# A change to a kernel

A Trainium2 kernel in Tile for eight cores. Each change is traced through the code before it is run; then its result is given, and at the end why.

## The inputs

From the reference program:

~~~python
kernel_name = 'mk_prb_d1_jaxref_r4_09bffb'
_drawn_inputs = setup_float32
def setup_float32(seed: int=0):
    np.random.seed(seed)
    _w = jnp.asarray
    def _L0_attn_setup():
        import jax, jax.numpy as jnp
        import numpy as np
        import math
        N_EMBD = 512
        N_HEADS = 16
        HEAD_DIM = N_EMBD // N_HEADS
        CTX = 512
        def alibi_bias(seq_len: int, n_heads: int) -> jnp.ndarray:
            i = jnp.arange(seq_len)[:, None]
            j = jnp.arange(seq_len)[None, :]
            pos = jnp.where(j <= i, (j - i).astype(jnp.float32), 0.0)
            slopes = 2.0 ** (-8.0 / jnp.arange(1, n_heads + 1, dtype=jnp.float32))
            return slopes[:, None, None] * pos[None, :, :]
        def causal_mask(seq_len: int) -> jnp.ndarray:
            i = jnp.arange(seq_len)[:, None]
            j = jnp.arange(seq_len)[None, :]
            return jnp.where(j > i, -jnp.inf, 0.0).astype(jnp.float32)
        key = jax.random.key(0)
        k_x, k_qkv, k_o = jax.random.split(key, 3)
        scale = 1.0 / math.sqrt(N_EMBD)
        x = jax.random.normal(k_x, (2, CTX, N_EMBD), dtype=jnp.float32)
        W_qkv = jax.random.normal(k_qkv, (N_EMBD, 3 * N_EMBD), dtype=jnp.float32) * scale
        W_o = jax.random.normal(k_o, (N_EMBD, N_EMBD), dtype=jnp.float32) * scale
        return {'x': x, 'W_qkv': W_qkv, 'W_o': W_o}
    _L0_attn_in = _L0_attn_setup()
    def _L0_ffn_setup():
        import jax, jax.numpy as jnp
        import numpy as np
        B, S, H, E = (4, 512, 512, 8)
        key = jax.random.key(0)
        k_x, k_wg, k_w, k_b = jax.random.split(key, 4)
        x = jax.random.normal(k_x, (B, S, H), dtype=jnp.float32)
        wg = jax.random.normal(k_wg, (H, E), dtype=jnp.float32) * (1.0 / np.sqrt(H))
        W = jax.random.normal(k_w, (E, H, H), dtype=jnp.float32) * (1.0 / np.sqrt(H))
        b = jax.random.normal(k_b, (E, H), dtype=jnp.float32) * 0.01
        return {'x': x, 'wg': wg, 'W': W, 'b': b}
    _L0_ffn_in = _L0_ffn_setup()
    _d = {'L0_attn_x': _L0_attn_in['x'], 'L0_attn_W_qkv': _L0_attn_in['W_qkv'], 'L0_attn_W_o': _L0_attn_in['W_o'], 'L0_ffn_wg': _L0_ffn_in['wg'], 'L0_ffn_W': _L0_ffn_in['W'], 'L0_ffn_b': _L0_ffn_in['b']}
    _x0 = _d['L0_attn_x']
    _d['L0_attn_x'] = jax.random.normal(jax.random.fold_in(jax.random.key(0), 1), (2, 2048, 512), dtype=_x0.dtype)
    del _x0
    return _d
def setup_float32(seed=0):
    import zlib
    import numpy as np
    out = dict(_drawn_inputs(seed))
    spreads = {}
    factors = {'L0_ffn_b': 8.0}
    for name, (base, spread) in spreads.items():
        noise = np.random.default_rng([zlib.crc32(name.encode()), seed]).standard_normal(out[name].shape)
        drawn = base * np.exp(spread * noise) if base else spread * noise
        out[name] = jnp.asarray(drawn.astype(out[name].dtype))
    for name, factor in factors.items():
        out[name] = (out[name] * factor).astype(out[name].dtype)
    return out
def setup_inputs():
    return {k: jnp.asarray(v).astype(jnp.bfloat16) for k, v in setup_float32(0).items()}
~~~

## The kernel

This version passes the check below. Parts that the changes do not touch are left out, as marked.

~~~python
import math
import ml_dtypes
import numpy as np
import concourse.bass as bass
import concourse.tile as tile
from concourse import mybir
dt = mybir.dt
BF, F32 = dt.bfloat16, dt.float32
AF = mybir.ActivationFunctionType
ALU = mybir.AluOpType
AX = mybir.AxisListType
G8 = [list(range(8))]
# ... lines 13 to 17 left out
def _pieces(v):
    out, r = [], np.float64(np.float32(v))
    for _ in range(3):
        p = np.float64(_bf(r).astype(np.float32))
        out.append(p)
# ... lines 23 to 43 left out
def kernel(tc: tile.TileContext, ins: dict, outs: list) -> None:
# ... lines 45 to 48 left out
    P = 128
# ... lines 50 to 66 left out
    from contextlib import ExitStack
    with ExitStack() as st:
        cst = st.enter_context(tc.sbuf_pool(name="cst", bufs=1))
        big = st.enter_context(tc.sbuf_pool(name="big", bufs=3))
        wk = st.enter_context(tc.sbuf_pool(name="wk", bufs=4))
        sm = st.enter_context(tc.sbuf_pool(name="sm", bufs=4))
        pp = st.enter_context(tc.sbuf_pool(name="pp", bufs=6))
        ps_s = st.enter_context(tc.psum_pool(name="ps_s", bufs=2))
        ps_a = st.enter_context(tc.psum_pool(name="ps_a", bufs=1))
        ps_o = st.enter_context(tc.psum_pool(name="ps_o", bufs=2))
# ... lines 77 to 79 left out
        b4 = (pidt // 4) * 4
        xl = cst.tile([P, 4, 512], BF, name="xl", tag="xl")
        xlv = x[bass.ds(pid // 4, 1), 0:512, :].rearrange("b (i p) d -> p (b i) d", p=P)
        xo = cst.tile([P, 4, 512], BF, name="xo")
        xv = x[bass.ds(pid // 4, 1), :, :].rearrange("b (g z j c) d -> j (b z) c g d", z=2, j=4, c=64)
        wq = cst.tile([P, 4, 3, P], BF, name="wq")
# ... lines 86 to 88 left out
        for s in range(3):
            nc.scalar.dma_start(out=wq[:, :, s, :], in_=wv[:, :, s, bass.ds((pida % 4) * P, P)])
        for z in range(2):
            nc.sync.dma_start(
                out=xo[64 * z : 64 * z + 64, 1, :],
                in_=xv[bass.ds(pid % 4, 1), z, :, 1, :].rearrange("a c d -> (a c) d"),
            )
        msk = cst.tile([P, 4], F32, name="msk")
        nc.scalar.dma_start(out=msk[:], in_=mkd[:, :])
        tab = [cst.tile([P, 2, 2048], BF, name=f"tab{i}") for i in range(2)]
        for i in range(2):
            (nc.vector if i % 2 else nc.gpsimd).memset(tab[i][:].bitcast(dt.uint32), 0)
        for i in range(2):
            for z in range(2):
                base = 64 * z + (32 if i % 2 == 0 else 0)
                nc.sync.dma_start(
                    out=tab[i][base : base + NR, :, :],
                    in_=tabs[bass.ds(pid % 4, 1), i, z, :, :, :].rearrange("a r s n -> (a r) s n"),
                )
        kst = cst.tile([P, 2, P], BF, name="kst")
        nc.scalar.dma_start(out=kst[:], in_=kdd[:, :, :])
        cau = cst.tile([P, P], BF, name="cau")
        nc.scalar.dma_start(out=cau[:], in_=czd[:, :])
        nc.sync.dma_start(out=xl[:, 2:4, :], in_=xlv[:, 2:4, :])
        for g in (2, 3, 0):
            for z in range(2):
                nc.sync.dma_start(
                    out=xo[64 * z : 64 * z + 64, g, :],
                    in_=xv[bass.ds(pid % 4, 1), z, :, g, :].rearrange("a c d -> (a c) d"),
                )
        ident = cst.tile([P, P], BF, name="ident")
        nc.gpsimd.memset(ident[:], 0.0)
        nc.gpsimd.affine_select(
            out=ident[:], in_=ident[:], compare_op=ALU.not_equal, fill=1.0,
            base=0, pattern=[[-1, P]], channel_multiplier=1,
        )
        wet = cst.tile([P, 4, 512], BF, name="wet", tag="xl")
        nc.sync.dma_start(out=wet[:], in_=we[0, :, :].rearrange("(t p) h -> p t h", p=P))
        wgt = cst.tile([P, 4, 8], BF, name="wgt")
        nc.sync.dma_start(out=wgt[:], in_=wg[:, :].rearrange("(k p) e -> p k e", p=P))
        ebt = cst.tile([P, 512], BF, name="ebt")
        nc.gpsimd.memset(ebt[:], 0.0)
        nc.sync.dma_start(out=ebt[0:8, :], in_=eb[:, :])
        wot = cst.tile([P, 4, 512], BF, name="wot")
        nc.sync.dma_start(out=wot[:], in_=wo[:, :].rearrange("(k p) o -> p k o", p=P))
        warm = sm.tile([P, 1], F32, name="warm", bufs=1)
        nc.gpsimd.memset(warm[:], 0.0)
        nc.scalar.activation(warm[:], warm[:], AF.Exp)
        nhalf = cst.tile([P, 4], F32, name="nhalf")
        nc.gpsimd.memset(nhalf[:], -0.5)
        def transpose4(src, dst, cp):
            pt = ps_o.tile([P, 4, P], BF, name="pt", tag="o")
            for k in range(4):
                nc.tensor.transpose(out=pt[:, k, :], in_=src[:, k * P : (k + 1) * P], identity=ident[:])
            cp(dst, pt[:])
        vcopy = lambda o, i: nc.vector.tensor_copy(o, i)
        scopy = lambda o, i: nc.scalar.copy(o, i)
        QT = [[cst.tile([P, 512], BF, name=f"q{g}{h}") for h in range(2)] for g in range(4)]
        KT = [[cst.tile([P, 512], BF, name=f"k{g}{h}") for h in range(2)] for g in range(4)]
        KD = [[cst.tile([P, 512], BF, name=f"kd{g}{h}") for h in range(2)] for g in range(4)]
        VT = [cst.tile([P, 4, 4, 33], BF, name=f"v{g}") for g in range(4)]
        for g in range(4):
            nc.gpsimd.memset(VT[g][:, :, :, 32:33], 1.0)
        xno = cst.tile([P, 4, 512], BF, name="xno")
        xoT = [cst.tile([P, 4, P], BF, name=f"xoT{g}") for g in range(4)]
        XL = [cst.tile([P, 4, 256], BF, name=f"XL{z}") for z in range(2)]
        XA = [None] + [big.tile([P, 8, 8, 64], BF, name=f"XA{g}", tag="b") for g in range(1, 4)]
        mv = cst.tile([P, 4, 2], F32, name="mv")
        rs = cst.tile([P, 4], F32, name="rs")
        mvl = cst.tile([P, 4, 2], F32, name="mvl")
        rsl = cst.tile([P, 4], F32, name="rsl")
        def stats(src, mv, rs, i):
            bs = sm.tile([P, 6], F32, name="bs")
            nc.vector.bn_stats(out=bs[:], in_=src[:, i, :])
            nc.vector.bn_aggr(out=mv[:, i, :], in_=bs[:])
            ve = sm.tile([P, 1], F32, name="ve")
            nc.vector.tensor_scalar_add(ve[:], mv[:, i, 1:2], 1e-5)
            nc.gpsimd.tensor_tensor(out=rs[:, i : i + 1], in0=ve[:], in1=nhalf[:, 0:1], op=ALU.pow)
        def apply(src, mv, rs, i, dst):
            nc.vector.tensor_scalar(
                out=dst, in0=src[:, i, :], scalar1=mv[:, i, 0:1], scalar2=rs[:, i : i + 1],
                op0=ALU.subtract, op1=ALU.mult,
            )
        def share_x(i):
            with tc.collective(replica_groups=G8, shared_outs=[XA[i][:]], sems=1) as cc:
                (recv,) = cc.sems
                inc = cc.remote_dma_broadcast_einops(
                    XA[i][:], xoT[i][:].rearrange("p k (z c) -> p (k z) c", z=2), remote_sem=recv,
                    repeat="R p k c -> S p k R c",
                )
                cc.wait_inc(recv, inc, acquire=[XA[i][:]])
        def qk_in(g, k, z):
            if g == 0:
                return XL[z][:, k, :]
            if z is None:
                return XA[g][:, 2 * k : 2 * k + 2, bass.ds(b4, 4), :].rearrange("p z r c -> p z (r c)")
        def v_in(g, k, i):
            z, h = i // 2, i % 2
# ... lines 187 to 218 stand in the diff
        class Attn:
            def __init__(self, t):
                self.t, self.g, self.c0 = t, t // 2, (t % 2) * 256
                others = [(m, h) for m in range(t) for h in range(2)]
                self.units = others[0:2] + [(t, 0), (t, 1)] + others[2:]
                self.P = {}
                self.acc = None
            def qk(self, n):
                m, half = self.units[n]
                diag = m == self.t
                g, c0 = self.g, self.c0
                S = ps_s.tile([P, 2, 512], F32, name="S")
                for j in range(2):
                    kb = 2 * m + j
                    parts = [(KT, 0, 256, j * 256)]
                    if diag:
                        parts = [(KD, 0, P, 0), (KT, P, P, P)] if j == 0 else [(KD, P, P, 256)]
                    for tb, q0, n_, c in parts:
                        for hh in range(2):
                            z = slice(64 * hh, 64 * hh + 64)
                            nc.tensor.matmul(
                                S[:, hh, c : c + n_],
                                tb[kb // 4][half][z, (kb % 4) * P : (kb % 4 + 1) * P],
                                QT[g][half][z, c0 + q0 : c0 + q0 + n_],
                                start=True, stop=True,
                            )
                w = 384 if diag else 512
                Pt = pp.tile([P, 2, 512], BF, name="Pt")
                nc.scalar.activation(Pt[:, :, 0:w], S[:, :, 0:w], AF.Exp)
                if diag:
                    dg = Pt[:].rearrange("p h (j c) -> p h j c", j=2)[:, :, :, 0:P]
                    nc.vector.tensor_tensor(
                        out=dg, in0=dg, in1=cau[:].unsqueeze(1).unsqueeze(1).to_broadcast([P, 2, 2, P]), op=ALU.min
                    )
                self.P[n] = Pt
            def pv(self, n):
                m, half = self.units[n]
                diag = m == self.t
                if self.acc is None:
                    self.acc = [ps_a.tile([P, 2, 4, 33], F32, name=f"acc{z}") for z in range(2)]
                    for z in range(2):
                        zs = slice(64 * z, 64 * z + 64)
                        nc.tensor.matmul(
                            self.acc[z][:], zer[zs, 0:P], zer[zs, :], start=True, stop=False, skip_group_check=True
                        )
                Pt = self.P.pop(n)
                for j in range(2):
                    kb = 2 * m + j
                    for hh in range(2):
                        head = half + 2 * hh
                        for qb in range(1 if diag and j else 0, 2):
                            c = 256 + (qb - 1) * P if diag and j else j * 256 + qb * P
                            for z in range(2):
                                zs = slice(64 * z, 64 * z + 64)
                                nc.tensor.matmul(
                                    self.acc[z][:, qb, head, :], Pt[zs, hh, c : c + P], VT[kb // 4][zs, kb % 4, head, :],
                                    start=False, stop=(n == len(self.units) - 1), skip_group_check=True,
                                )
            def norm(self):
                acc = self.acc
                o1 = wk.tile([P, 2, 4, 33], F32, name="o1", bufs=2)
                nc.vector.tensor_copy(o1[:], acc[1][:])
                o0 = wk.tile([P, 2, 4, 33], F32, name="o0", bufs=2)
# ... lines 282 to 288 stand in the diff
            def trans(self):
                pt = ps_o.tile([P, 2, P], BF, name="pty", tag="o")
                for qb in range(2):
                    nc.tensor.transpose(
                        out=pt[:, qb, :], in_=self.y[:, qb, :, :].rearrange("p h d -> p (h d)"), identity=ident[:]
                    )
                z = self.t % 2
                for d in range(2):
# ... lines 297 to 303 stand in the diff
        slot = cst.tile([P, 4], dt.int32, name="slot")
        ovi = cst.tile([P, 3], dt.int32, name="ovi")
        xsb = cst.tile([P, 11, 512], BF, name="xsb")
        xsd = nc.dram_tensor("xsd", [11 * P, 512], BF).ap()
        ysd = nc.dram_tensor("ysd", [11 * P, 512], BF).ap()
# ... lines 309 to 324 stand in the diff
        nc.gpsimd.memset(ones[:], 1.0)
        upr = cst.tile([P, P], BF, name="upr")
        nc.gpsimd.affine_select(
            out=upr[:], in_=ones[:], compare_op=ALU.is_gt, fill=0.0, base=0, pattern=[[1, P]], channel_multiplier=-1,
# ... lines 329 to 354 stand in the diff
                nc.vector.tensor_scalar_mul(lg[:, i, :], lg[:, i, :], rs[:, i : i + 1])
                nc.vector.max(out=mx[:, i, :], in_=lg[:, i, :])
                nc.vector.max_index(out=ix[:, i, :], in_max=mx[:, i, :], in_values=lg[:, i, :])
# ... lines 358 to 371 stand in the diff
                nc.tensor.matmul(
                    cum[:, i + 1 :, :], ones[:], oh[:, i : i + 1, :].to_broadcast([P, 3 - i, 8]),
                    start=False, stop=(i == 2),
                )
# ... lines 376 to 383 stand in the diff
            nc.vector.tensor_scalar(out=n8[:], in0=tot[:], scalar1=128.0, scalar2=None, op0=ALU.is_gt)
            for lim in (256.0, 384.0):
                nc.vector.scalar_tensor_tensor(
                    out=n8[:], in0=tot[:], scalar=lim, in1=n8[:], op0=ALU.is_gt, op1=ALU.add
                )
            nc.vector.tensor_copy(inc[:, 0:1], n8[:, 0:1])
            for e in range(1, 8):
                nc.vector.tensor_tensor(
                    out=inc[:, e : e + 1], in0=inc[:, e - 1 : e], in1=n8[:, e : e + 1], op=ALU.add
                )
            nc.vector.tensor_tensor(out=n8[:], in0=inc[:], in1=n8[:], op=ALU.subtract)
            nc.vector.tensor_tensor(
                out=m2[:], in0=oh[:], in1=n8[:].unsqueeze(1).to_broadcast([P, 4, 8]), op=ALU.mult
            )
            nc.vector.reduce_sum(out=xs[:], in_=m2[:], axis=AX.X)
            nc.vector.tensor_tensor(out=xs[:], in0=xs[:], in1=ixf[:], op=ALU.subtract)
            nc.vector.tensor_scalar(out=xs[:], in0=xs[:], scalar1=128.0, scalar2=896.0, op0=ALU.mult, op1=ALU.add)
            nc.vector.scalar_tensor_tensor(
                out=xs[:], in0=pos[:], scalar=128.0, in1=xs[:], op0=ALU.is_ge, op1=ALU.mult
            )
            nc.vector.tensor_tensor(out=xs[:], in0=xs[:], in1=pos[:], op=ALU.add)
            nc.vector.scalar_tensor_tensor(
                out=xs[:], in0=ixf[:], scalar=128.0, in1=xs[:], op0=ALU.mult, op1=ALU.add
            )
            nc.vector.tensor_copy(slot[:], xs[:])
            ov = nt("ov", [3, 8])
            ovs = nt("ovs", [3])
            nc.vector.tensor_tensor(
                out=ov[:], in0=inc[:].unsqueeze(1).to_broadcast([P, 3, 8]),
                in1=iota8[:, 0:3].unsqueeze(2).to_broadcast([P, 3, 8]), op=ALU.is_le,
            )
            nc.vector.reduce_sum(out=ovs[:], in_=ov[:], axis=AX.X)
            nc.vector.tensor_scalar(out=ovi[:], in0=ovs[:], scalar1=7.0, scalar2=None, op0=ALU.min)
            sc = []
            for i in range(4):
                d = nc.gpsimd.indirect_dma_start(
                    out=xsd[:, :], out_offset=bass.IndirectOffsetOnAxis(ap=slot[:, i : i + 1], axis=0),
                    in_=xno[:, i, :], in_offset=None,
                )
                for p in sc:
                    tc.declare_no_dep(d.ins, p.ins, reason="every token has a slot of its own")
                sc.append(d)
            for c in ((0, 4), (4, 8), (8, 11)):
                nc.sync.dma_start(
                    out=xsb[:, c[0] : c[1], :],
                    in_=xsd[c[0] * P : c[1] * P, :].rearrange("(s p) d -> p s d", p=P),
                )
            nc.vector.reduce_sum(out=ssum[:], in_=el[:], axis=AX.X)
            nc.vector.reciprocal(gate[:], ssum[:])
# ... lines 433 to 455 stand in the diff
        def combine():
            for i in range(4):
                yg = wk.tile([P, 512], BF, name="yg", bufs=2)
                nc.gpsimd.indirect_dma_start(
                    out=yg[:], out_offset=None, in_=ysd[:, :],
                    in_offset=bass.IndirectOffsetOnAxis(ap=slot[:, i : i + 1], axis=0),
                )
                nc.vector.scalar_tensor_tensor(
                    out=acc_m[:, i, :], in0=yg[:], scalar=gate[:, i : i + 1], in1=xo[:, i, :],
                    op0=ALU.mult, op1=ALU.add,
# ... lines 466 to 502 stand in the diff
            transpose4(xn[:], XL[i // 2][:, :, (i % 2) * P : (i % 2 + 1) * P], scopy)
# ... lines 504 to 521 stand in the diff
            ats[0].qk(0)
# ... lines 523 to 573 stand in the diff
                        a, n = seq[i + d]
                        a.qk(n)
# ... lines 576 to 596 stand in the diff
~~~

## The check

Each version is built for the chip and then run in the instruction-level simulator with its race detector on. The run must end, and the outputs must be finite and agree with the reference within bounds. A version can fail by a data race, a semaphore race, a deadlock, NaN or inf, wrong values, a read of memory that it has not written, or a refusal by the build. The simulator fills memory that was never written with NaN and refuses most reads of bytes that still belong to an earlier tile. Tile gives a tile its slot at its first write; tiles of one tag take their slots in the order in which the code first writes them, while other ready work may be reordered; a deadlock over slots is found when the kernel is built.

## Change 1, to the kernel above

~~~diff
--- before.py
+++ after.py
@@ -187,32 +187,33 @@
             if g == 0:
                 return XL[z][:, k, h * P : (h + 1) * P]
             return XA[g][:, 2 * k + z, bass.ds(b4 + 2 * h, 2), :].rearrange("p r c -> p (r c)")
-        def prep(g, z=None):
+        def prep(g, s, z=None):
             lo, n = (0, 512) if z is None else (256 * z, 256)
-            for s, dst in ((0, QT[g]), (1, KT[g])):
+            if s < 2:
+                dst = (QT, KT)[s][g]
                 ps = ps_o.tile([P, n], F32, name="pqk", tag="o")
                 for k in range(4):
                     nc.tensor.matmul(ps[:], wq[:, k, s, :], qk_in(g, k, z), start=(k == 0), stop=(k == 3))
-                    yield n
                 for h in range(2):
                     nc.vector.scalar_tensor_tensor(
                         out=dst[h][:, lo : lo + n], in0=ps[:], scalar=msk[:, 2 * s + h : 2 * s + h + 1],
                         in1=tab[h][:, s, g * 512 + lo : g * 512 + lo + n], op0=ALU.mult, op1=ALU.add,
                     )
-                    if s:
-                        (nc.vector if z == 0 else nc.gpsimd).tensor_tensor(
+                if s:
+                    for h in range(2):
+                        nc.vector.tensor_tensor(
                             out=KD[g][h][:, lo : lo + n].rearrange("p (a c) -> p a c", c=P),
                             in0=dst[h][:, lo : lo + n].rearrange("p (a c) -> p a c", c=P),
                             in1=kst[:, h : h + 1, :].to_broadcast([P, n // P, P]), op=ALU.add,
                         )
+                return
             ps = ps_o.tile([P, n // P, 4, 32], F32, name="pv", tag="o")
             for i in range(n // P):
                 for k in range(4):
                     nc.tensor.matmul(
                         ps[:, i, :, :], v_in(g, k, lo // P + i), wq[:, k, 2, :], start=(k == 0), stop=(k == 3)
                     )
-                yield 512
-            (vcopy if g > 1 else scopy)(VT[g][:, lo // P : (lo + n) // P, :, 0:32], ps[:])
+            (scopy if g == 0 else vcopy)(VT[g][:, lo // P : (lo + n) // P, :, 0:32], ps[:])
         zer = cst.tile([P, 264], BF, name="zer")
         nc.gpsimd.memset(zer[:], 0.0)
         yT = [cst.tile([P, 2, 4, 2, 64], BF, name=f"yT{g}") for g in range(4)]
@@ -282,7 +283,7 @@
                 nc.vector.tensor_tensor(out=o0[:], in0=acc[0][:], in1=o1[:], op=ALU.add)
                 rec = sm.tile([P, 2, 4, 1], F32, name="rec")
                 nc.vector.reciprocal(rec[:], o0[:, :, :, 32:33])
-                self.y = wk.tile([P, 2, 4, 32], BF, name="y")
+                self.y = wk.tile([P, 2, 4, 32], BF, name="y", bufs=2)
                 nc.vector.tensor_tensor(
                     out=self.y[:], in0=o0[:, :, :, 0:32], in1=rec[:].to_broadcast([P, 2, 4, 32]), op=ALU.mult
                 )
@@ -297,7 +298,7 @@
                     nc.vector.tensor_copy(
                         yT[self.g][:, d, :, z, :], pt[:].rearrange("p a (h c) -> p (a h) c", c=64)
                     )
-        Wall = cst.tile([P, 8, 2048], BF, name="Wall")
+        Wall = [cst.tile([P, 8, 512], BF, name=f"Wall{k}") for k in range(4)]
         wT = cst.tile([P, 4, 512], BF, name="wT")
         acc_m = cst.tile([P, 4, 512], F32, name="acc_m")
         gate = cst.tile([P, 4], F32, name="gate")
@@ -309,16 +310,17 @@
         zx = cst.tile([P, 512], BF, name="zx")
         nc.gpsimd.memset(zx[:], 0.0)
         combT = cst.tile([P, 512], BF, name="combT")
-        def share_w():
+        def share_w(k):
+            pt = ps_o.tile([P, 4, P], BF, name="pt", tag="o")
             for tt in range(4):
-                transpose4(wet[:, tt, :], wT[:, :, tt * P : (tt + 1) * P], scopy)
-                yield 512
-            with tc.collective(replica_groups=G8, shared_outs=[Wall[:]], sems=1, stream="w") as cc:
+                nc.tensor.transpose(out=pt[:, tt, :], in_=wet[:, tt, k * P : (k + 1) * P], identity=ident[:])
+            nc.vector.tensor_copy(wT[:, k, :], pt[:].rearrange("p a b -> p (a b)"))
+            with tc.collective(replica_groups=G8, shared_outs=[Wall[k][:]], sems=1) as cc:
                 (recv,) = cc.sems
                 inc = cc.remote_dma_broadcast_einops(
-                    Wall[:], wT[:].rearrange("p k o -> p (k o)"), remote_sem=recv, repeat="R p f -> S p R f"
-                )
-                cc.wait_inc(recv, inc, acquire=[Wall[:]])
+                    Wall[k][:], wT[:, k, :], remote_sem=recv, repeat="R p f -> S p R f"
+                )
+                cc.wait_inc(recv, inc, acquire=[Wall[k][:]])
         iota8 = cst.tile([P, 8], F32, name="iota8")
         nc.gpsimd.iota(iota8[:], pattern=[[1, 8]], base=0, channel_multiplier=0, allow_small_or_imprecise_dtypes=True)
         ones = cst.tile([P, P], BF, name="ones")
@@ -329,26 +331,24 @@
         )
         cb = cst.tile([P, 4, P], BF, name="cb")
         nc.gpsimd.memset(cb[:], 0.0)
-        def route():
+        nt = lambda n, sh, d=F32: sm.tile([P] + sh, d, name=n, bufs=1)
+        sgs, nmean, ixf, ssum = nt("sgs", [8]), nt("nmean", [4]), nt("ixf", [4]), nt("ssum", [4])
+        lg, mx, ix, el = nt("lg", [4, 8]), nt("mx", [4, 8]), nt("ix", [4, 8], dt.uint32), nt("el", [4, 8])
+        oh = nt("oh", [4, 8], BF)
+        xrs = [None] * 4
+        def route_t(i):
+            xrs[i] = wk.tile([P, 4, P], BF, name="xr", bufs=4)
+            transpose4(xo[:, i, :], xrs[i][:], vcopy)
+        def route_l():
             sg = ps_o.tile([P, 8], F32, name="sg", tag="o")
             for k in range(4):
                 nc.tensor.matmul(sg[:], ones[:], wgt[:, k, :], start=(k == 0), stop=(k == 3))
-            sgs = sm.tile([P, 8], F32, name="sgs", bufs=1)
             nc.vector.tensor_copy(sgs[:], sg[:])
-            nmean = sm.tile([P, 4], F32, name="nmean", bufs=1)
             nc.vector.tensor_scalar_mul(nmean[:], mv[:, :, 0], -1.0)
-            lg = sm.tile([P, 4, 8], F32, name="lg", bufs=1)
-            mx = sm.tile([P, 4, 8], F32, name="mx", bufs=1)
-            ix = sm.tile([P, 4, 8], dt.uint32, name="ix", bufs=1)
-            ixf = sm.tile([P, 4], F32, name="ixf", bufs=1)
-            ssum = sm.tile([P, 4], F32, name="ssum", bufs=1)
             for i in range(4):
-                xr = wk.tile([P, 4, P], BF, name="xr", bufs=2)
-                transpose4(xo[:, i, :], xr[:], vcopy)
-                yield 512
                 pl = ps_o.tile([P, 8], F32, name="pl", tag="o")
                 for k in range(4):
-                    nc.tensor.matmul(pl[:], xr[:, k, :], wgt[:, k, :], start=(k == 0), stop=(k == 3))
+                    nc.tensor.matmul(pl[:], xrs[i][:, k, :], wgt[:, k, :], start=(k == 0), stop=(k == 3))
                 nc.vector.scalar_tensor_tensor(
                     out=lg[:, i, :], in0=sgs[:], scalar=nmean[:, i : i + 1], in1=pl[:], op0=ALU.mult, op1=ALU.add
                 )
@@ -358,14 +358,13 @@
             nmx = sm.tile([P, 4, 1], F32, name="nmx", bufs=1)
             nc.vector.tensor_copy(ixf[:], ix[:, :, 0])
             nc.vector.tensor_copy(nmx[:], mx[:, :, 0:1])
-            oh = sm.tile([P, 4, 8], BF, name="oh", bufs=1)
             nc.vector.tensor_tensor(
                 out=oh[:], in0=iota8[:].unsqueeze(1).to_broadcast([P, 4, 8]),
                 in1=ixf[:].unsqueeze(2).to_broadcast([P, 4, 8]), op=ALU.is_equal,
             )
             nc.vector.tensor_tensor(out=lg[:], in0=lg[:], in1=nmx[:].to_broadcast([P, 4, 8]), op=ALU.subtract)
-            el = sm.tile([P, 4, 8], F32, name="el", bufs=1)
             nc.scalar.activation(el[:], lg[:], AF.Exp)
+        def route_c():
             cum = ps_o.tile([P, 4, 8], F32, name="cum", tag="o")
             nc.tensor.matmul(cum[:], upr[:], oh[:], start=True, stop=False)
             for i in range(3):
@@ -376,8 +375,6 @@
             tot = ps_o.tile([P, 8], F32, name="tot", tag="o")
             for i in range(4):
                 nc.tensor.matmul(tot[:], ones[:], oh[:, i, :], start=(i == 0), stop=(i == 3))
-            yield 128
-            nt = lambda n, sh: sm.tile([P] + sh, F32, name=n, bufs=1)
             n8, inc, m1, m2, pos, xs = nt("n8", [8]), nt("inc", [8]), nt("m1", [4, 8]), nt("m2", [4, 8]), nt("pos", [4]), nt("xs", [4])
             nc.vector.tensor_tensor(out=m1[:], in0=oh[:], in1=cum[:], op=ALU.mult)
             nc.vector.reduce_sum(out=pos[:], in_=m1[:], axis=AX.X)
@@ -433,23 +430,23 @@
             nc.vector.tensor_tensor(
                 out=cb[:, :, 0:8], in0=oh[:], in1=gate[:].unsqueeze(2).to_broadcast([P, 4, 8]), op=ALU.mult
             )
+        def route_b():
             for i in range(4):
                 pt = ps_o.tile([P, P], BF, name="ptc", tag="o")
                 nc.tensor.transpose(out=pt[:], in_=cb[:, i, :], identity=ident[:])
                 nc.vector.tensor_copy(combT[:, i * P : (i + 1) * P], pt[:])
-                yield 128
+        xts = [None] * 11
+        def expert_t(c):
+            xts[c] = wk.tile([P, 4, P], BF, name="xt", bufs=2)
+            transpose4(xsb[:, c, :], xts[c][:], vcopy)
         def expert(c):
-            xt = wk.tile([P, 4, P], BF, name="xt", bufs=2)
-            transpose4(xsb[:, c, :], xt[:], vcopy)
-            yield 512
+            xt = xts[c]
             if c >= 8:
                 oe = nc.tensor.value_load(ovi[0:1, c - 8 : c - 7], min_val=0, max_val=7)
             ps = ps_o.tile([P, 512], F32, name="pm", tag="o")
             for k in range(4):
-                ks = slice(k * 512, (k + 1) * 512)
-                w = Wall[:, c, ks] if c < 8 else Wall[:, bass.ds(oe, 1), ks].rearrange("p a f -> p (a f)")
+                w = Wall[k][:, c, :] if c < 8 else Wall[k][:, bass.ds(oe, 1), :].rearrange("p a f -> p (a f)")
                 nc.tensor.matmul(ps[:], xt[:, k, :], w, start=(k == 0), stop=(k == 3))
-                yield 512
             ys = wk.tile([P, 512], BF, name="ys", bufs=2)
             nc.vector.tensor_copy(ys[:], ps[:])
             nc.sync.dma_start(out=ysd[c * P : (c + 1) * P, :], in_=ys[:])
@@ -466,37 +463,44 @@
                 )
         ov = out[:, :, :].rearrange("b (g z j c) d -> g z c b j d", z=2, j=4, c=64)
         yrs = [None] * 4
-        def exchange(g):
-            yr = yrs[g] = wk.tile([P, 8, P], BF, name=f"yr{g}", bufs=1)
-            with tc.collective(replica_groups=G8, shared_outs=[yr[:]], sems=1) as cc:
+        def exchange(g, z=None):
+            if yrs[g] is None:
+                yrs[g] = wk.tile([P, 8, 2, 64], BF, name=f"yr{g}", bufs=1)
+                if z == 0:
+                    nc.vector.memset(yrs[g][:, :, 1, :], 0.0)
+            yr = yrs[g][:].rearrange("p r z c -> p r (z c)") if z is None else yrs[g][:, :, z, :]
+            src = yT[g][:].rearrange("p b j z c -> p (b j) (z c)")
+            if z is not None:
+                src = yT[g][:].rearrange("p b j z c -> p (b j) z c")[:, :, z, :]
+            with tc.collective(replica_groups=G8, shared_outs=[yr], sems=1) as cc:
                 (recv,) = cc.sems
-                inc = cc.remote_dma_broadcast_einops(
-                    yr[:], yT[g][:].rearrange("p b j z c -> p (b j) (z c)"), remote_sem=recv, rearrange="R p S f -> S p R f"
-                )
-                cc.wait_inc(recv, inc, acquire=[yr[:]])
-        def finish(g):
+                inc = cc.remote_dma_broadcast_einops(yr, src, remote_sem=recv, rearrange="R p S f -> S p R f")
+                cc.wait_inc(recv, inc, acquire=[yr])
+        def finish(g, z=None):
             yr = yrs[g]
+            zs = [0, 1] if z is None else [z]
+            ps_ = slice(64 * zs[0], 64 * zs[-1] + 64)
             ps = ps_o.tile([P, 512], F32, name="pwo", tag="o")
             nc.tensor.matmul(ps[:], combT[:, g * P : (g + 1) * P], ebt[:], start=True, stop=False)
             for q in range(4):
                 nc.tensor.matmul(
-                    ps[:], yr[:, bass.ds(b4 + q, 1), :].rearrange("p a c -> p (a c)"), wot[:, q, :],
+                    ps[:], yr[:, bass.ds(b4 + q, 1), :, :].rearrange("p a z c -> p (a z c)"), wot[:, q, :],
                     start=False, stop=(q == 3),
                 )
-                yield 512
-            og = wk.tile([P, 512], BF, name=f"og{g}", bufs=1)
-            nc.vector.tensor_tensor(out=og[:], in0=ps[:], in1=acc_m[:, g, :], op=ALU.add)
+            og = wk.tile([P, 512], BF, name="og", bufs=2)
+            nc.vector.tensor_tensor(out=og[ps_, :], in0=ps[ps_, :], in1=acc_m[ps_, g, :], op=ALU.add)
             oa = big.tile([P, 8, 512], BF, name="oa", tag="b")
-            with tc.collective(replica_groups=G8, shared_outs=[oa[:]], sems=1) as cc:
+            with tc.collective(replica_groups=G8, shared_outs=[oa[ps_, :, :]], sems=1) as cc:
                 (recv,) = cc.sems
-                inc = cc.remote_dma_broadcast_einops(oa[:], og[:], remote_sem=recv, repeat="R p f -> S p R f")
-                cc.wait_inc(recv, inc, acquire=[oa[:]])
+                inc = cc.remote_dma_broadcast_einops(
+                    oa[ps_, :, :], og[ps_, :], remote_sem=recv, repeat="R p f -> S p R f"
+                )
+                cc.wait_inc(recv, inc, acquire=[oa[ps_, :, :]])
             for b in range(2):
-                for z in range(2):
+                for zz in zs:
                     nc.sync.dma_start(
-                        out=ov[g, z, :, b, :, :], in_=oa[64 * z : 64 * z + 64, 4 * b : 4 * b + 4, :]
+                        out=ov[g, zz, :, b, :, :], in_=oa[64 * zz : 64 * zz + 64, 4 * b : 4 * b + 4, :]
                     )
-        done = set()
         def tr_local(i):
             xn = wk.tile([P, 512], BF, name="xnl", bufs=2)
             apply(xl, mvl, rsl, i, xn[:])
@@ -504,18 +508,17 @@
         def tr_own(i):
             apply(xo, mv, rs, i, xno[:, i, :])
             transpose4(xno[:, i, :], xoT[i][:], scopy)
-            if i:
-                share_x(i)
+            share_x(i)
         ats = [Attn(t) for t in range(8)]
         E = mybir.EngineType
-        with tc.manual_schedule(engines={E.PE, E.DVE, E.Activation, E.Pool}):
+        with tc.manual_schedule(engines={E.PE, E.DVE, E.Activation}):
             stats(xl, mvl, rsl, 0)
             stats(xl, mvl, rsl, 1)
             tr_local(0)
             tr_local(1)
             stats(xo, mv, rs, 1)
-            for _ in prep(0, 0):
-                pass
+            for s in range(3):
+                prep(0, s, 0)
             tr_own(1)
             stats(xl, mvl, rsl, 2)
             stats(xl, mvl, rsl, 3)
@@ -523,51 +526,42 @@
             ats[0].qk(1)
             tr_local(2)
             tr_local(3)
-            for _ in prep(0, 1):
-                pass
+            for i in (2, 3, 0):
+                stats(xo, mv, rs, i)
+            for s in range(3):
+                prep(0, s, 1)
             ats[0].pv(0)
             ats[0].pv(1)
+            tr_own(2)
             ats[0].norm()
-            stats(xo, mv, rs, 2)
-            tr_own(2)
-            ats[0].trans()
-        def chain():
-            yield from prep(1)
-            done.add("prep1")
-            yield from share_w()
-            for i in (3, 0):
-                stats(xo, mv, rs, i)
-                tr_own(i)
-                yield 512
-            nc.sync.dma_start(
-                out=xsd[:, :].rearrange("(s p) d -> p s d", p=P), in_=zx[:].unsqueeze(1).to_broadcast([P, 11, 512])
-            )
-            yield from prep(2)
-            done.add("prep2")
-            yield from route()
-            yield from prep(3)
-            done.add("prep3")
-            for c in range(11):
-                yield from expert(c)
-            combine()
-            yield 0
-            for g in range(3):
-                yield from finish(g)
-        work = chain()
-        rate = [2100, 2100, 2300, 2300, 1700, 1700, 1700, 1700]
-        debt = 0
-        def fill(cols, until=None):
-            nonlocal debt
-            debt += cols
-            while debt > 0 or (until and until not in done):
-                c = next(work, None)
-                if c is None:
-                    debt = 0
-                    break
-                debt -= c
+            apply(xo, mv, rs, 0, xno[:, 0, :])
+        nc.sync.dma_start(
+            out=xsd[:, :].rearrange("(s p) d -> p s d", p=P), in_=zx[:].unsqueeze(1).to_broadcast([P, 11, 512])
+        )
         seq = [(a, n) for a in ats[1:] for n in range(len(a.units))]
+        plan = {
+            0: [(ats[0].trans,), (prep, 1, 0), (prep, 1, 1)],
+            1: [(prep, 1, 2), (route_t, 0), (route_t, 1), (share_w, 0)],
+            2: [(route_t, 2), (route_t, 3), (share_w, 1)],
+            3: [(route_l,), (prep, 2, 0), (share_w, 2)],
+            4: [(route_c,), (prep, 2, 1), (prep, 2, 2), (share_w, 3)],
+            5: [(tr_own, 3)],
+            6: [(route_b,)],
+            9: [(prep, 3, 0)],
+            10: [(prep, 3, 1)],
+            11: [(prep, 3, 2)],
+        }
+        add = lambda p, *task: plan.setdefault(p, []).append(task)
+        for c in range(11):
+            add(9 + c, expert_t, c)
+            add(10 + c, expert, c)
+        add(22, combine)
+        add(23, finish, 0)
+        add(25, finish, 1)
+        add(27, finish, 2)
+        add(31, finish, 3, 0)
         with tc.manual_schedule(engines={E.PE, E.Pool}):
-            pend = None
+            pend = []
             for i in range(0, len(seq) + 2, 2):
                 for d in range(2):
                     if i + d < len(seq):
@@ -576,21 +570,21 @@
                     if i + d >= 2:
                         a, n = seq[i + d - 2]
                         a.pv(n)
+                for a in pend:
+                    a.trans()
+                    if a.g == 3:
+                        exchange(3, a.t % 2)
+                    elif a.t % 2:
+                        exchange(a.g)
+                pend = []
                 if i >= 2:
                     a, n = seq[i - 1]
                     if n == len(a.units) - 1:
                         a.norm()
-                        pend = a
-                nxt = seq[i + 2] if i + 2 < len(seq) else None
-                if i < len(seq):
-                    fill(rate[seq[i][0].t], until=f"prep{nxt[0].g}" if nxt and nxt[1] == 0 and nxt[0].t % 2 == 0 else None)
-                if pend is not None:
-                    pend.trans()
-                    if pend.t % 2:
-                        exchange(pend.g)
-                    pend = None
-            for _ in work:
-                pass
-            for g in (3,):
-                for _ in finish(g):
-                    pass
+                        pend = [a]
+                for task in plan.get(i // 2, ()):
+                    task[0](*task[1:])
+            for a in pend:
+                a.trans()
+                exchange(3, 1)
+            finish(3, 1)
~~~

### Trace

1. The diff, hunk by hunk.
 - `prep(g, s, z)`: one call per Q, K or V; PSUM tag "o"; the KD add is always on `nc.vector`; the V copy engine changes.
 - `y`: bufs 4 to 2.
 - `Wall`: four tiles of [P, 8, 512].
 - `share_w(k)`: four transposes into one "pt", a copy to `wT[:, k, :]`, one broadcast per k; `stream="w"` is removed.
 - `route` becomes `route_t`, `route_l`, `route_c` and `route_b`; `xr` has bufs 4; the small tiles are hoisted.
 - `expert` is split, with `xts` carrying the transposed chunk.
 - `exchange` and `finish` take z; `yr` is [P, 8, 2, 64]; `og` is one tag with bufs 2; `oa` uses partition slices.
 - `tr_own` always calls `share_x(i)`.
 - Prologue: Pool leaves the first manual schedule; statistics move; `tr_own(2)` moves; `apply` for 0 stands alone.
 - `chain` and `fill` become the table `plan`; `pend` becomes a list, handled after the pv calls.

2. `prep`. For g=0, z=0 the calls s=0,1,2 write `QT[0]`, `KT[0]`/`KD[0]` and `VT[0]`, columns or blocks of the first half. n=256 float32 is 1 KiB; for z=None n=512 is 2 KiB, exactly one bank. Each `ps` is read only within its own call, so two "o" slots suffice. The KD add has SBUF operands on `nc.vector`. Its inputs all start at partition 0, as does `scalar=msk[...]`, so the Trainium skill's rule on VectorE inputs in different quadrants is not touched.

3. Are the prep calls in time? `seq` has 4+6+8+10+12+14+16 = 70 entries, and trip p = i//2 issues qk for entries 2p and 2p+1. Attention 2 starts at entry 4, p=2; `prep(1, 0)` and `(1, 1)` are at p=0 and `(prep, 1, 2)` at p=1. Attention 4 starts at entry 18, p=9; group 2 is finished at p=4. Attention 6 starts at entry 40, p=20; group 3 is finished at p=11. Each precedes its reader.

4. `share_x(0)` would index `XA[0]`, which is `None`. The calls are `tr_own(1)`, `tr_own(2)` and `(tr_own, 3)`. Index 0 goes through `apply(xo, mv, rs, 0, xno[:, 0, :])`, so that line is never reached with i=0.

5. Who writes each slice of `xno`, and when? The tile is [P, 4, 512]. Slice 1 comes from `tr_own(1)` and slices 2 and 0 from `tr_own(2)` and the bare `apply`, all in the prologue. Slice 3 has one writer, `apply(xo, mv, rs, i, xno[:, i, :])` inside `tr_own(3)`, and the table has it as `5: [(tr_own, 3)]`.

6. Who reads slice 3? The scatter loop `for i in range(4): d = nc.gpsimd.indirect_dma_start(... in_=xno[:, i, :], in_offset=None)` lies between `def route_c():` and `def route_b():`, so it belongs to `route_c`. The table has `4: [(route_c,), ...]`. Tasks run by `for task in plan.get(i // 2, ())`, so p=4 (i=8) is traced before p=5 (i=10).

7. Could something close this? In the removed `chain`, the loop `for i in (3, 0): ... tr_own(i)` ran before `yield from route()`. The new prologue loop `for i in (2, 3, 0): stats(xo, mv, rs, i)` writes only `mv` and `rs` for index 3, not `xno`. No memset of `xno` is printed: it is created by a bare `cst.tile`. The omitted sections that precede that creation cannot name it, and the later blocks are all in the diff. Tile derives dependencies from traced order, so the later write becomes a write after the read, and it cannot be hoisted in front of the scatter.

8. Hence the scatter for i=3 sends 128 rows of 512 bf16 from bytes never written. Slices 0 to 2 have given the tile its slot, in a pool with bufs=1 under its own tag, so slice 3 is fresh NaN-filled memory. Those rows would go to `xsd`, be loaded into `xsb`, and enter `expert_t`. The NaN is a consequence of the unwritten read, which comes first.

9. Routing data otherwise. `route_t` 0..3 run at p=1 and 2, filling four `xr` slots that stay live until `route_l` at p=3. `oh` and `el` are written there before `route_c`. `cum` and `tot` occupy both "o" slots and are read inside `route_c`. `route_b` at p=6 follows the write of `cb`. `xts[c]` is written at p=9+c and read at p=10+c; two slots hold it. These close.

10. `Wall[k]` is shared at p=1..4; the first `expert` is at p=10. Four separate waits with `acquire=[Wall[k][:]]` replace one. `wet` shares tag "xl" with `xl`, whose last reader `tr_local(3)` precedes `share_w(0)`.

11. Group 3 output. Attention 6 ends at entry 53: norm at i=56, `trans` and `exchange(3, 0)` at p=29, before `finish(3, 0)` at p=31. The z=1 half is zeroed by `nc.vector.memset(yrs[g][:, :, 1, :], 0.0)`, so the full-width `yr` read sees written bytes. `finish(3, 1)` follows `exchange(3, 1)`. Half slices start at partitions 0 or 64 on every operand of the `og` add. Tag "b" first writes run XA1, XA2, XA3 (p=5), then `oa` at p=23, after `prep(3, 2)`.

12. Space: `xr` adds 2 KiB, `og` drops from 4 to 2 KiB, `y` frees 1 KiB, `Wall` stays 32 KiB. PSUM pools keep their shapes: four banks for `S`, two for `acc`, two for "o". No growth.

13. Weighing: the one fault found is certain on every schedule. `route_c` at p=4 reads `xno[:, 3, :]`, whose only writer stands at p=5. Finite but wrong values do not fit, since the bytes are unwritten rather than stale; a race does not fit, since the later write is ordered behind the read. The nearest alternative label is the NaN that those bytes carry onward. The forecast is a failure by a read of memory that was never written.

Verdict before the run: it reads memory that it has not written, or goes out of bounds (chance of passing: 3 in 100).

### Result

The version read memory that it had not written, or went out of bounds.

~~~text
concourse.bass_interp.WorkerFailure: Worker process crashed during simulation: 2 (exit code 1), 3 (exit code 1), 5 (exit code 1), 6 (exit code 1), 8 (exit code 1)
Worker 2 raised RuntimeError: Attempt to read data for sbuf tensor xno_206 (id: 49) accessed memory that's uninitialized
(The other workers' errors are in this exception's `raised`, and on stderr.)
~~~

## Trying a fix

Steps 5 to 8 found this fault: `xno_206` is `xno`, and the bytes the message calls uninitialized are slice 3, scattered by `route_c` at p=4 before `tr_own(3)` at p=5. Worker 2 is one of the listed workers. Its write has to be traced first, so `tr_own(3)` moves ahead of `route_c`.

~~~diff
--- before.py
+++ after.py
@@ -545,6 +545,5 @@
             2: [(route_t, 2), (route_t, 3), (share_w, 1)],
             3: [(route_l,), (prep, 2, 0), (share_w, 2)],
-            4: [(route_c,), (prep, 2, 1), (prep, 2, 2), (share_w, 3)],
-            5: [(tr_own, 3)],
+            4: [(tr_own, 3), (route_c,), (prep, 2, 1), (prep, 2, 2), (share_w, 3)],
             6: [(route_b,)],
             9: [(prep, 3, 0)],
~~~

The scatter's fourth read now depends on `apply` for slice 3; its `mv` and `rs` come from the prologue. Space is unchanged, `XA[3]` still takes the third slot of tag "b", and the "o" tiles are each read within their own task. The broadcast of `XA[3]` now precedes that of `Wall[3]`, in one order on all cores. The main risk is a fault hidden so far in the half-width exchange or the half-partition output of group 3. Chance of passing: 82 in 100.

The patched version passed the check.

The run confirms that `route_c` at p=4 works once `tr_own(3)` is traced before it, though the patched version was not run on a chip. The patch cures the fault: the scatter now reads written data. It gives up the separate trip: p=4 carries five tasks and p=5 none. The code shows another place, not run: `route_c` at p=5 behind `tr_own(3)`, still ahead of `route_b` at p=6.

## Why change 1 failed

The deciding rule is that memory may not be read before it is written, and it comes from the stated check. Tile takes dependencies from the traced order, so a write traced after the read gives the read no data to wait for. Before the change, `chain` ran `tr_own(i)` for 3 and 0 ahead of `route()`. A chip would be harmed too, as the code shows: 128 token rows would go to the experts holding leftover bytes (not run).

The trace in hindsight. The forecast before the first run was right, and by the real cause. Steps 5 to 7 decided it.

Step 11 is false in "norm at i=56, `trans` and `exchange(3, 0)` at p=29". Entry 53 is `seq[i - 1]` at i=54, so norm falls at p=27, and `trans` with `exchange(3, 0)` at i=56, p=28. Its conclusion stands, since `finish(3, 0)` is at p=31.

These counts recompute: 70 entries, starts at 4, 18 and 40, and the slot sizes. The patched version keeps the other changed parts, including the half-width exchange and output of group 3, and the simulator raised no objection to them.

To carry over. When a fixed task table replaces a sequential chain, list for each slice of a shared tile which task writes it and which task first reads it, and compare their positions, including writes hidden inside a helper such as `tr_own`.
